# A change to a kernel

A Trainium2 kernel in Tile. Each change is traced through the code before it is run; then its result is given, and at the end why.

## The inputs

From the reference program:

~~~python
kernel_name = 'mk_hybrid_d1_jaxref_r4_fc7ed8'
~~~

The reference program's inputs, by name, type and shape:

~~~text
L0_attn_a_query: float32 [2, 1024, 512]
L0_attn_a_Wq: float32 [512, 512]
L0_attn_a_Wk: float32 [512, 512]
L0_attn_a_Wv: float32 [512, 512]
L0_attn_a_Wout: float32 [512, 512]
L0_attn_a_lambda_q1: float32 [16]
L0_attn_a_lambda_k1: float32 [16]
L0_attn_a_lambda_q2: float32 [16]
L0_attn_a_lambda_k2: float32 [16]
L0_attn_a_rms_weight: float32 [32]
L0_attn_b_ln_w: float32 [512]
L0_attn_b_ln_b: float32 [512]
L0_attn_b_W_in: float32 [512, 1536]
L0_attn_b_b_in: float32 [1536]
L0_attn_b_W_out: float32 [512, 512]
L0_attn_b_b_out: float32 [512]
L0_ffn_router_w: float32 [8, 512]
L0_ffn_down_w: float32 [8, 16, 512]
L0_ffn_up_w: float32 [8, 512, 16]
~~~

## The kernel

This version passes the check below. Parts that the changes do not touch are left out, as marked.

~~~python
import math
from contextlib import ExitStack
import numpy as np
import concourse.bass as bass
import concourse.tile as tile
from concourse import mybir
from concourse.masks import make_identity
from concourse._compat import with_exitstack
F32 = mybir.dt.float32
AF = mybir.ActivationFunctionType
ALU = mybir.AluOpType
AX = mybir.AxisListType
PSUM = bass.MemoryType.PSUM
P = 128
NB, T, E = 2, 1024, 512
NT = NB * T
JT = T // P
NTILE = NT // P
EC = E // P
NH, HD = 16, 16
NQ = 4
NE, NI = 8, 16
LAMBDA_INIT = 0.8 - 0.6 * math.exp(-0.3 * 12)
EPS = 1e-5
NEG = -1e30
def constants():
    f = np.float32
    t = np.arange(T, dtype=f)
    def tiled(a):
        return np.ascontiguousarray(a.reshape(JT, P, -1).transpose(1, 0, 2).reshape(P, -1))
    inv = (f(1.0) / np.power(f(10000.0), np.arange(0, HD, 2, dtype=f) / f(HD))).astype(f)
    fr = np.outer(t, inv).astype(f)
    rope_a = np.concatenate([tiled(np.cos(fr)), tiled(np.sin(fr)), tiled(-np.sin(fr))], axis=1).astype(f)
    rot = E // 2
    inv = (f(1.0) / np.power(f(10000.0), np.arange(0, rot, 2, dtype=f) / f(rot))).astype(f)
    fr = (t[:, None] * inv[None, :]).astype(f)
    rope_b = np.concatenate([tiled(np.cos(fr)), tiled(np.sin(fr))], axis=1).astype(f)
    x = np.linspace(0.0, 1.0, T // 2 + 1)
    taps = np.fft.irfft(np.exp(-0.5 * (x / 0.15) ** 2), n=T)
    lag = (128 * np.arange(JT)[None, :, None] + np.arange(P)[None, None, :] - np.arange(P)[:, None, None]) % T
    filt_k = taps[lag].reshape(P, JT * P).astype(f)
    tri = np.tile(np.tril(np.ones((NE, NE), f), -1).reshape(1, -1), (P, 1))
    return {"c_rope_a": rope_a, "c_rope_b": rope_b, "c_filt": filt_k, "c_tri": tri}
@with_exitstack
def hybrid_layer_kernel(ctx: ExitStack, tc: tile.TileContext, i: dict, out: bass.AP):
# ... lines 46 to 48 left out
    const = ctx.enter_context(tc.tile_pool(name="const", bufs=1))
    stat = ctx.enter_context(tc.tile_pool(name="stat", bufs=4))
    x_dram = i["query"].rearrange("b (j p) e -> p (b j) e", p=P)
    out_v = out.rearrange("b (j p) e -> p (b j) e", p=P)
    ident = const.tile([P, P], F32, tag="ident", name="ident")
    make_identity(nc, ident)
    def rsqrt(v, n, key):
        r0 = stat.tile([P, n], F32, tag=f"r0_{n}", name=f"r0_{key}")
        nc.scalar.activation(r0, v, AF.Ln)
        nc.scalar.activation(r0, r0, AF.Exp, scale=-0.5)
        t = stat.tile([P, n], F32, tag=f"rt_{n}", name=f"rt_{key}")
        nc.vector.scalar_tensor_tensor(t, v, -0.5, r0, ALU.mult, ALU.mult)
        nc.vector.tensor_mul(t, t, r0)
        r = stat.tile([P, n], F32, tag=f"rr_{n}", name=f"rr_{key}")
        nc.vector.scalar_tensor_tensor(r, t, 1.5, r0, ALU.add, ALU.mult)
        return r
    def norm_stats(srcs, key):
        n = len(srcs)
        mv = stat.tile([P, n, 2], F32, tag=f"mv_{n}", name=f"mv_{key}")
        for k, s in enumerate(srcs):
            st = stat.tile([P, 6], F32, tag="bnst", name=f"bn_{key}_{k}")
            nc.vector.bn_stats(st, s)
            nc.vector.bn_aggr(mv[:, k, :], st)
        v = stat.tile([P, n], F32, tag=f"var_{n}", name=f"var_{key}")
        nc.vector.tensor_scalar_add(v, mv[:, :, 1], EPS)
        return mv, rsqrt(v, n, key)
    def normalize(dst, src, mv, rstd, k):
        nc.vector.tensor_scalar(
            dst, src, mv[:, k, 0:1], rstd[:, k : k + 1], ALU.subtract, ALU.mult
        )
    PLACE = [4, 5, 6, 7, 3, 2, 1, 0]
    late = ctx.enter_context(ExitStack())
    with ExitStack() as sa:
        keep = sa.enter_context(tc.tile_pool(name="keep", bufs=1))
        a_sb = [keep.tile([P, JT, E], F32, tag=f"a{b}", name=f"a_{b}") for b in range(NB)]
        wrms = keep.tile([P, 1], F32, tag="wrms", name="wrms")
        neg_lam = keep.tile([P, 1], F32, tag="neg_lam", name="neg_lam")
        with ExitStack() as sp:
            early = ExitStack()
            wa = early.enter_context(tc.tile_pool(name="wa", bufs=1, side="right"))
            proj = early.enter_context(tc.tile_pool(name="proj", bufs=2, side="right"))
            big = sp.enter_context(tc.tile_pool(name="big", bufs=1))
            tally = sp.enter_context(tc.tile_pool(name="tally", bufs=2))
            work = sp.enter_context(tc.tile_pool(name="work", bufs=2))
            ps_s = sp.enter_context(tc.tile_pool(name="ps_s", bufs=3, space=PSUM))
            ps_m = sp.enter_context(tc.tile_pool(name="ps_m", bufs=2, space=PSUM))
            def misc(name):
                return ps_m.tile([P, 512], F32, tag="misc", name=name)
            def spare(name):
                return ps_s.tile([P, 2, 512], F32, tag="s", name=name)[:, 0, :]
            xin = {}
            def load_x(n):
                xin[n] = proj.tile([P, E], F32, tag="xin", name=f"xin_{n}", bufs=4)
                nc.sync.dma_start(xin[n], x_dram[:, n, :])
            for n in range(4):
                load_x(n)
            rope_a = wa.tile([P, 3, JT, HD // 2], F32, tag="rope_a", name="rope_a_sb")
            nc.sync.dma_start(rope_a, i["c_rope_a"].rearrange("p (s j f) -> p s j f", s=3, j=JT))
            wqkv = wa.tile([P, EC, NQ, 384], F32, tag="wqkv", name="wqkv")
            for qt in range(NQ):
                for w, name in enumerate(("Wq", "Wk", "Wv")):
                    nc.sync.dma_start(
                        wqkv[:, :, qt, w * P : (w + 1) * P],
                        i[name][:, qt * P : (qt + 1) * P].rearrange("(c p) f -> p c f", p=P),
                    )
                if qt == 0:
                    for n in range(4, JT):
                        load_x(n)
            for k in range(4):
                nc.sync.dma_start(wrms[32 * k : 32 * k + 32, :], i["rms_weight"].rearrange("(p o) -> p o", o=1))
            lam_in = wa.tile([P, 4, HD], F32, tag="lam_in", name="lam_in")
            for k, name in enumerate(("lambda_q1", "lambda_q2", "lambda_k1", "lambda_k2")):
                nc.sync.dma_start(lam_in[:, k, :], i[name].partition_broadcast(P))
            wdr = const.tile([P, EC, P + NE], F32, tag="wdr", name="wdr_sb")
            nc.sync.dma_start(wdr, i["w_dr"].rearrange("(c p) f -> p c f", p=P))
            wup = const.tile([P, E], F32, tag="wup", name="wup_sb")
            nc.sync.dma_start(wup, i["w_up"])
            tri = const.tile([P, NE, NE], F32, tag="tri", name="tri_sb")
            nc.sync.dma_start(tri, i["c_tri"].rearrange("p (e f) -> p e f", e=NE))
            mask = big.tile([P, T], F32, tag="mask", name="mask")
            nc.gpsimd.memset(mask, 0.0)
            nc.gpsimd.affine_select(
                out=mask[:, T - P : T],
                in_=mask[:, T - P : T],
# ... lines 133 to 139 left out
            for k in range(2):
                qp = wa.tile([P, 16, 32], F32, tag=f"qkpad{k}", name=f"qkpad{k}")
                nc.gpsimd.memset(qp, 0.0)
                qkpads.append(qp)
            vals = [big.tile([P, JT, P], F32, tag=f"v{k}", name=f"v{k}") for k in range(3)]
            lp = wa.tile([P, 2, HD], F32, tag="lp", name="lp")
            nc.vector.tensor_mul(lp, lam_in[:, 0:2, :], lam_in[:, 2:4, :])
            ls = wa.tile([P, 2], F32, tag="ls", name="ls")
# ... lines 148 to 154 left out
            def norm(b, g):
                xs = [xin[b * JT + 2 * g + k] for k in range(2)]
                mv, rstd = norm_stats(xs, f"a{b}_{g}")
                for k in range(2):
                    normalize(xs[k], xs[k], mv, rstd, k)
            def spread(b, j, bank):
                if j == 0:
                    xnT[b] = wa.tile([P, EC, T], F32, tag="xnT", name=f"xnT_{b}")
                xt = xin[b * JT + j]
                tp = bank(f"xnTp_{b}_{j}")
                for c in range(EC):
                    nc.tensor.transpose(tp[:, c * P : (c + 1) * P], xt[:, c * P : (c + 1) * P], ident)
                nc.scalar.copy(xnT[b][:, :, j * P : (j + 1) * P], tp.rearrange("p (c q) -> p c q", c=EC))
            qkT = {}
            COS, SIN, NSIN = range(3)
            def project(b, qt, j, bank, lo=0, hi=384):
                pp = bank(f"qkv_{b}_{qt}_{j}_{lo}")
                for c in range(EC):
                    nc.tensor.matmul(
                        pp[:, lo:hi],
                        xnT[b][:, c, j * P : (j + 1) * P],
                        wqkv[:, c, qt, lo:hi],
                        start=(c == 0),
                        stop=(c == EC - 1),
                    )
                if hi == 384:
                    nc.scalar.copy(vals[(b * NQ + qt) % 3][:, j, :], pp[:, 256:384])
                if lo == 256:
                    return
                key = f"{b}_{qt}_{j}"
                raw = proj.tile([P, 16, HD // 2, 2], F32, tag="raw", name=f"raw_{key}")
                nc.scalar.copy(raw, pp[:, 0:256].rearrange("p (g f s) -> p g f s", g=16, s=2))
                cos = rope_a[:, COS, j, None, :, None].to_broadcast([P, 16, HD // 2, 2])
                sin = rope_a[:, SIN, j, None, :].to_broadcast([P, 16, HD // 2])
                nsin = rope_a[:, NSIN, j, None, :].to_broadcast([P, 16, HD // 2])
                rb = proj.tile([P, 16, HD // 2, 2], F32, tag="rb", name=f"rb_{key}")
                nc.gpsimd.tensor_mul(rb[:, :, :, 0], raw[:, :, :, 1], nsin)
                nc.gpsimd.tensor_mul(rb[:, :, :, 1], raw[:, :, :, 0], sin)
                nc.gpsimd.tensor_mul(raw, raw, cos)
                nc.gpsimd.tensor_add(
                    qkpads[j % 2][:, :, 0:HD],
                    raw.rearrange("p g f s -> p g (f s)"),
                    rb.rearrange("p g f s -> p g (f s)"),
                )
            def turn(b, qt, j, bank):
                if j == 0:
                    qkT[b, qt] = big.tile([P, 2, 2, T], F32, tag="qkT", name=f"qkT_{b}_{qt}", bufs=2)
                tp = bank(f"qkTp_{b}_{qt}_{j}")
                qp = qkpads[j % 2]
                for c in range(4):
                    nc.tensor.transpose(
                        tp[:, c * P : (c + 1) * P],
                        qp[:, 4 * c : 4 * c + 4, :].rearrange("p g f -> p (g f)"),
                        ident,
                    )
                nc.scalar.copy(
                    qkT[b, qt][:, :, :, j * P : (j + 1) * P], tp.rearrange("p (s k q) -> p s k q", s=2, k=2)
                )
            PHASES = []
            for h in range(2):
                for e in range(4):
                    PHASES.append([(h, 7 - e, 5 * h + e, 0)] + ([(h, e - 1, 5 * h + e, 1)] if e else []))
            PHASES.insert(4, [(0, 3, 4, 1), (1, 3, 9, 1)])
            NP = len(PHASES)
            units = [(b, qt, blk) for b in range(NB) for qt in range(NQ) for blk in range(2)]
            NU = len(units)
            least, sums = {}, {}
            weights, turned = {}, {}
            held = {}
            def scores(n, ph):
                b, qt, blk = units[n]
                t = qkT[b, qt]
                rows = PHASES[ph]
                if ph == 0:
                    least[n] = tally.tile([P, 10, 2, 2], F32, tag="least", name=f"least_{n}")
                    sums[n] = [
                        tally.tile([P, 10, 2], F32, tag=f"sums{mm}", name=f"sums{mm}_{n}")
                        for mm in range(2)
                    ]
                    nc.gpsimd.memset(sums[n][0], 1.0)
                key = f"{n}_{ph}"
                s = [ps_s.tile([P, T], F32, tag="s", name=f"s{mm}_{key}") for mm in range(2)]
                ps = [
                    work.tile([P, T], F32, tag=f"p{mm}", name=f"p{mm}_{key}", bufs=(4, 2)[mm])
                    for mm in range(2)
                ]
                pieces, spans, at = [], [], 0
                for h, j, e, side in rows:
                    w = P * (j + 1)
                    spans.append((at, w, e, side))
                    for s0 in range(0, w, 512):
                        pieces.append((h, j, at + s0, s0, min(512, w - s0)))
                    at += w
                assert at == T
                for h, j, c0, s0, w in pieces:
                    for mm in range(2):
                        r0 = 64 * h + 32 * mm
                        nc.tensor.matmul(
                            s[mm][:, c0 : c0 + w],
                            t[r0 : r0 + HD, 0, blk, j * P : (j + 1) * P],
                            t[r0 : r0 + HD, 1, blk, s0 : s0 + w],
                            start=True,
                            stop=True,
                        )
                held[n, ph] = s, ps, spans
            def exponentials(n, ph):
                s, ps, spans = held[n, ph]
                for mm in range(2):
                    for c0, w, e, side in spans:
                        low = least[n][:, e, side, mm : mm + 1]
                        sv = s[mm][:, c0 : c0 + w]
                        nc.vector.tensor_tensor_reduce(
                            sv, sv, mask[:, T - w : T], -(HD**-0.5), 3.0e38, ALU.add, ALU.min, low
                        )
                    for c0, w, e, side in spans:
                        low = least[n][:, e, side, mm : mm + 1]
                        sv = s[mm][:, c0 : c0 + w]
                        nc.scalar.activation(
                            ps[mm][:, c0 : c0 + w],
                            sv,
                            AF.Exp,
                            bias=low,
                            scale=-1.0,
                            accum_out=sums[n][mm][:, e, side : side + 1],
                        )
            def join(n, ph):
                _, ps, spans = held.pop((n, ph))
                key = f"{n}_{ph}"
                (e0, i0), (e1, i1) = spans[0][2:], spans[-1][2:]
                if len(spans) == 1:
                    pick = (slice(None), slice(e0, e0 + 1), i0)
                elif e0 == e1:
                    pick = (slice(None), e0, slice(0, 2))
                else:
                    pick = (slice(None), slice(e0, e1 + 1, e1 - e0), 1)
                ratio = tally.tile([P, 2], F32, tag="ratio", name=f"ratio_{key}", bufs=4)
                rv = ratio[:, 0 : len(spans)]
                nc.vector.reciprocal(rv, sums[n][1][pick])
                nc.vector.scalar_tensor_tensor(rv, sums[n][0][pick], neg_lam, rv, ALU.mult, ALU.mult)
                for k, (c0, w, e, side) in enumerate(spans):
                    nc.vector.scalar_tensor_tensor(
                        ps[0][:, c0 : c0 + w],
                        ps[1][:, c0 : c0 + w],
                        ratio[:, k : k + 1],
                        ps[0][:, c0 : c0 + w],
                        ALU.mult,
                        ALU.add,
                    )
                weights[n, ph] = ps[0]
            def transpose(n, ph, half):
                if half == 0:
                    dt = work.tile([P, JT, P], F32, tag="dt", name=f"dt_{n}_{ph}", bufs=7)
                    k = 0
                    for h, j, _, _ in PHASES[ph]:
                        for kk in range(j + 1):
                            turned[n, h, j, kk] = (dt, k)
                            k += 1
                    weights[n, ph] = (weights[n, ph], dt)
                d, dt = weights[n, ph]
                tp = misc(f"dtp_{n}_{ph}_{half}")
                for k in range(4):
                    c0 = 512 * half + k * P
                    nc.tensor.transpose(tp[:, k * P : (k + 1) * P], d[:, c0 : c0 + P], ident)
                nc.scalar.copy(dt[:, 4 * half : 4 * half + 4, :], tp.rearrange("p (k q) -> p k q", k=4))
            def weigh(n, h):
                b, qt, blk = units[n]
                po = misc(f"po_{n}_{h}")
                col = 32 * (2 * blk + h)
                order = [[(7 - g, k) for k in range(8 - g)] + [(g, k) for k in range(g + 1)] for g in range(4)]
                for step in range(JT + 1):
                    for g in range(4):
                        j, k = order[g][step]
                        dt, at = turned[n, h, j, k]
                        c0 = 0 if j >= 4 else P
                        nc.tensor.matmul(
                            po[32 * g : 32 * g + 32, c0 : c0 + P],
                            vals[(b * NQ + qt) % 3][:, k, col : col + 32],
                            dt[:, at, :],
                            start=(k == 0),
                            stop=(k == j),
                            tile_position=(0, 32 * g),
                        )
                oT = work.tile([P, 2 * P], F32, tag="oT", name=f"oT_{n}_{h}")
                nc.scalar.copy(oT, po[:, 0 : 2 * P])
                turned[n, h] = oT
            def finish(n, h):
                key = f"{n}_{h}"
                oT = turned[n, h]
                tp = misc(f"oTp_{key}")
                for k in range(2):
                    nc.tensor.transpose(tp[:, k * P : (k + 1) * P], oT[:, k * P : (k + 1) * P], ident)
                turned[n, h] = tp
            def place(n, h):
                b, qt, blk = units[n]
                key = f"{n}_{h}"
                tp = turned[n, h]
                rec = tally.tile([P, 5, 2], F32, tag="rec", name=f"rec_{key}")
                nc.vector.reciprocal(rec, sums[n][0][:, 5 * h : 5 * h + 5, :])
                col = 32 * (4 * qt + 2 * blk + h)
                for side in range(2):
                    nc.vector.tensor_mul(
                        a_sb[b][:, 4 * side : 4 * side + 4, col : col + 32],
                        tp[:, side * P : (side + 1) * P].rearrange("p (g f) -> p g f", g=4),
                        rec[:, side : side + 4, side, None].to_broadcast([P, 4, 32]),
                    )
            small, large = {}, {}
            def at(which, t, what, *args):
                which.setdefault(t, []).append((what, args))
            def do(which, t):
                for what, args in which.pop(t, ()):
                    what(*args)
            for n in range(NU):
                t = n * NP
                nxt = n // 2 + 1
                if nxt < NB * NQ:
                    b, qt = divmod(nxt, NQ)
                    for k, (t_in, t_turn, t_v) in enumerate(((0, 3, 3), (1, 4, 4), (4, 6, 6), (5, 8, 8))):
                        j = 4 * (n % 2) + k
                        if qt == 0:
                            if j % 2 == 0:
                                for q in range(2):
                                    at(large, t + t_in - 12 + q, load_x, b * JT + j + q)
                                at(large, t + t_in - 4, norm, b, j // 2)
                            at(small, t + t_in - 1, spread, b, j, misc)
                        at(large, t + t_in, project, b, qt, j, misc, 0, 256)
                        at(large, t + t_v, project, b, qt, j, misc, 256, 384)
                        at(small, t + t_turn, turn, b, qt, j, misc)
                for h, (t_sum, t_end) in enumerate(((7, 8), (NP + 2, NP + 3))):
                    at(large, t + t_sum, weigh, n, h)
                    at(small, t + t_end, finish, n, h)
                    at(large, t + t_end, place, n, h)
            ordered = {mybir.EngineType.PE, mybir.EngineType.DVE, mybir.EngineType.Activation}
            with tc.manual_schedule(engines=ordered):
                for j in range(JT):
                    if j % 2 == 0:
                        norm(0, j // 2)
                    spread(0, j, spare)
                for j in range(JT + 1):
                    if j < JT:
                        project(0, 0, j, spare)
                    if j >= 1:
                        turn(0, 0, j - 1, spare)
                for t in range(NU * NP + 4):
                    now, last, old = (divmod(t - k, NP) if 0 <= t - k < NU * NP else None for k in range(3))
                    if now:
                        scores(*now)
# ... lines 401 to 409 left out
                    if t == (NU - 2) * NP:
                        early.close()
                        xpool = late.enter_context(
                            tc.tile_pool(name="xpool", bufs=1, side="right", reuse_waits="tile")
                        )
                        x_sb = xpool.tile([P, NTILE, E], F32, tag="x", name="x_sb")
                        for g in range(4):
                            nc.sync.dma_start(x_sb[:, 4 * g : 4 * g + 4, :], x_dram[:, 4 * g : 4 * g + 4, :])
                        mixw = sa.enter_context(
                            tc.tile_pool(name="mixw", bufs=1, side="right", reuse_waits="tile")
                        )
                        filt = mixw.tile([P, JT, P], F32, tag="filt", name="filt_sb")
                        nc.sync.dma_start(filt, i["c_filt"].rearrange("p (d q) -> p d q", d=JT))
                        wout = mixw.tile([P, EC, E], F32, tag="wout", name="wout_sb")
                        nc.sync.dma_start(wout, i["Wout"].rearrange("(c p) f -> p c f", p=P))
                        for c in range(EC):
                            nc.gpsimd.tensor_scalar_mul(wout[:, c, :], wout[:, c, :], wrms)
                assert not small and not large
        with ExitStack() as sb:
            wb = sb.enter_context(tc.tile_pool(name="wb", bufs=1, reuse_waits="tile"))
            work = sb.enter_context(tc.tile_pool(name="workb", bufs=2, reuse_waits="tile"))
            ps_w = sb.enter_context(tc.tile_pool(name="ps_w", bufs=6, space=PSUM))
            ps_t = sb.enter_context(tc.tile_pool(name="ps_t", bufs=2, space=PSUM))
            def load_b(name, src, shape):
                t = wb.tile(shape, F32, tag=name, name=f"{name}_sb")
                nc.sync.dma_start(t, src)
                return t
            win = wb.tile([P, EC, 3 * E], F32, tag="win", name="win_sb")
            for c in range(EC):
                nc.sync.dma_start(win[:, c, :], i["W_in"][c * P : (c + 1) * P, :])
            lnw = load_b("lnw", i["ln_w"].rearrange("(c p) -> p c", p=P), [P, EC])
            lnb = load_b("lnb", i["ln_b"].rearrange("(c p) -> p c", p=P), [P, EC])
            rope_b = load_b(
                "rope_b", i["c_rope_b"].rearrange("p (s j f) -> p s j f", s=2, j=JT), [P, 2, JT, E // 4]
            )
            wob = load_b("wob", i["W_out"].rearrange("(c p) f -> p c f", p=P), [P, EC, E])
            bias = wb.tile([P, 3 * E], F32, tag="bias", name="bias_sb")
            nc.sync.dma_start(bias, i["b_in"].partition_broadcast(P))
            bout = wb.tile([P, E], F32, tag="bout", name="bout_sb")
            nc.sync.dma_start(bout, i["b_out"].partition_broadcast(P))
            one = wb.tile([P, 1], F32, tag="one", name="one")
            nc.gpsimd.memset(one, 1.0)
            def wide(name):
                return ps_w.tile([P, 512], F32, tag="wide", name=name)
            def w2k(name, tag, bufs=2):
                return work.tile([P, E], F32, tag=tag, name=name, bufs=bufs)
            def transposed(dst, src, key):
                tp = ps_t.tile([P, 512], F32, tag="tp", name=f"tp_{key}")
                for c in range(EC):
                    nc.tensor.transpose(tp[:, c * P : (c + 1) * P], src[:, c * P : (c + 1) * P], ident)
                nc.scalar.copy(dst, tp.rearrange("p (c q) -> p c q", c=EC))
            def moments(n, key):
                st = stat.tile([P, 6], F32, tag="bnst", name=f"bn_{key}")
                nc.vector.bn_stats(st, x_sb[:, n, :])
                mv = stat.tile([P, 2], F32, tag="mv", name=f"mv_{key}")
                nc.vector.bn_aggr(mv, st)
                return mv
            ys, yns, yTs = {}, {}, {}
            def filtered(n):
                b, j = divmod(n, JT)
                y = wide(f"y_{n}")
                for k in range(JT):
                    nc.tensor.matmul(
                        y, filt[:, (j - k) % JT, :], a_sb[b][:, PLACE[k], :], start=(k == 0), stop=(k == JT - 1)
                    )
                sq = w2k(f"sq_{n}", "sq", bufs=1)
                nc.scalar.activation(sq, y, AF.Square)
                ms = stat.tile([P, NH], F32, tag="ms", name=f"ms_{n}")
# ... lines 478 to 481 left out
                nc.vector.tensor_mul(
                    yns[n].rearrange("p (h f) -> p h f", h=NH),
                    y.rearrange("p (h f) -> p h f", h=NH),
                    r[:, :, None].to_broadcast([P, NH, 2 * HD]),
                )
            def mixed(n):
                yT = work.tile([P, EC, P], F32, tag="yT", name=f"yT_{n}", bufs=1)
                transposed(yT, yns[n], f"y{n}")
                yTs[n] = yT
            def projected(n):
                z = wide(f"z_{n}")
                for c in range(EC):
                    nc.tensor.matmul(z, yTs[n][:, c, :], wout[:, c, :], start=(c == 0), stop=(c == EC - 1))
                nc.vector.tensor_add(x_sb[:, n, :], x_sb[:, n, :], z)
            scales, xns, xTs, hidden, acts = {}, {}, {}, {}, {}
            def expert_norm(ns, which):
                key = f"f{which}_{ns[0]}"
                g = len(ns)
                mv = stat.tile([P, g, 2], F32, tag=f"mv_{g}", name=f"mv_{key}")
                for k, n in enumerate(ns):
                    st = stat.tile([P, 6], F32, tag="bnst", name=f"bn_{key}_{k}")
                    nc.vector.bn_stats(st, x_sb[:, n, :])
                    nc.vector.bn_aggr(mv[:, k, :], st)
                v = stat.tile([P, g], F32, tag=f"var_{g}", name=f"var_{key}")
                nc.vector.tensor_scalar_add(v, mv[:, :, 1], EPS)
                r = rsqrt(v, g, key)
                if g == 1:
                    xns[n] = w2k(f"xn_{key}", "xn")
                    nc.vector.tensor_scalar(xns[n], x_sb[:, n, :], mv[:, 0, 0:1], r, ALU.subtract, ALU.mult)
                    return
                shift = stat.tile([P, g], F32, tag=f"shift_{g}", name=f"shift_{key}")
                nc.vector.scalar_tensor_tensor(shift, mv[:, :, 0], -1.0, r, ALU.mult, ALU.mult)
                for k, n in enumerate(ns):
                    scales[n] = r[:, k : k + 1], shift[:, k : k + 1]
            def expert_turn(ns, which):
                for n in ns:
                    if n in scales:
                        r, shift = scales.pop(n)
                        xns[n] = w2k(f"xn_g{n}", "xn")
                        nc.scalar.activation(xns[n], x_sb[:, n, :], AF.Identity, bias=shift, scale=r)
                    key = f"f{which}_{n}"
                    xTs[n] = work.tile([P, EC, P], F32, tag="fxT", name=f"xT_{key}", bufs=4)
                    transposed(xTs[n], xns.pop(n), key)
            def expert_hidden(ns, which):
                key = f"f{which}_{ns[0]}"
                hidden[key] = banks = []
                for k0 in range(0, len(ns), 2):
                    part = ns[k0 : k0 + 2]
                    hr = wide(f"hr_{key}_{k0}")[:, 0 : len(part) * (P + NE)]
                    hr = hr.rearrange("p (k f) -> p k f", k=len(part))
                    for k, n in enumerate(part):
                        xT = xTs.pop(n)
                        for c in range(EC):
                            nc.tensor.matmul(
                                hr[:, k, :], xT[:, c, :], wdr[:, c, :], start=(c == 0), stop=(c == EC - 1)
                            )
                    banks.append((slice(k0, k0 + len(part)), hr[:, :, 0:P], hr[:, :, P : P + NE]))
            def expert_gate(ns, which):
                key = f"f{which}_{ns[0]}"
                g = len(ns)
                banks = hidden.pop(key)
                sg = work.tile([P, 4, P], F32, tag="sg", name=f"sg_{key}")[:, 0:g, :]
                mx = stat.tile([P, g], F32, tag=f"mx_{g}", name=f"mx_{key}")
                w = stat.tile([P, g, NE], F32, tag=f"gw_{g}", name=f"gw_{key}")
                for ks, h, logits in banks:
                    nc.vector.tensor_scalar_max(sg[:, ks, :], h, -88.0)
                    nc.vector.tensor_reduce(mx[:, ks], logits, AX.X, ALU.max)
                    nc.vector.tensor_sub(
                        w[:, ks, :], logits, mx[:, ks, None].to_broadcast([P, ks.stop - ks.start, NE])
                    )
                nc.scalar.activation(w, w, AF.Exp)
                nc.scalar.activation(sg, sg, AF.Exp, scale=-1.0)
                nc.scalar.activation(sg, sg, AF.Ln, bias=one)
                nc.scalar.activation(sg, sg, AF.Exp, scale=-1.0)
                sm = stat.tile([P, g], F32, tag=f"sm_{g}", name=f"sm_{key}")
                nc.vector.tensor_reduce(sm, w, AX.X, ALU.add)
                nc.vector.reciprocal(sm, sm)
                nc.vector.tensor_mul(w, w, sm[:, :, None].to_broadcast([P, g, NE]))
                other = w[:, :, None, :].to_broadcast([P, g, NE, NE])
                own = w[:, :, :, None].to_broadcast([P, g, NE, NE])
                both = work.tile([P, 2, 4, NE, NE], F32, tag="xn", name=f"ranks_{key}")
                gt, eq = both[:, 0, 0:g], both[:, 1, 0:g]
                nc.vector.tensor_tensor(gt, other, own, ALU.is_gt)
                nc.vector.tensor_tensor(eq, other, own, ALU.is_equal)
                nc.vector.tensor_mul(eq, eq, tri[:, None, :, :].to_broadcast([P, g, NE, NE]))
                nc.vector.tensor_add(gt, gt, eq)
                rank = stat.tile([P, g, NE], F32, tag=f"rank_{g}", name=f"rank_{key}")
                nc.vector.tensor_reduce(rank, gt, AX.X, ALU.add)
                gate = stat.tile([P, g, NE], F32, tag=f"gate_{g}", name=f"gate_{key}")
# ... lines 571 to 573 left out
                sgv = sg.rearrange("p k (e f) -> p k e f", e=NE)
                nc.vector.tensor_mul(sgv, sgv, gate[:, :, :, None].to_broadcast([P, g, NE, NI]))
                acts[key] = sg
            def expert_back(ns, which):
                key = f"f{which}_{ns[0]}"
                g = len(ns)
                sg = acts.pop(key)
                tp = ps_t.tile([P, 4, P], F32, tag="tp", name=f"atp_{key}")[:, 0:g, :]
                for k in range(g):
                    nc.tensor.transpose(tp[:, k, :], sg[:, k, :], ident)
                aT = work.tile([P, 4, P], F32, tag="aT", name=f"aT_{key}", bufs=1)[:, 0:g, :]
                nc.scalar.copy(aT, tp)
                acts[key] = aT
            def expert_up(ns, which):
                key = f"f{which}_{ns[0]}"
                aT = acts.pop(key)
                for k, n in enumerate(ns):
                    po = wide(f"po_{key}_{k}")
                    nc.tensor.matmul(po, aT[:, k, :], wup, start=True, stop=True)
                    nc.vector.tensor_add(x_sb[:, n, :], x_sb[:, n, :], po)
                    if which == 1:
                        nc.sync.dma_start(out_v[:, n, :], x_sb[:, n, :])
            def prepare():
                lnb_w = work.tile([P, EC, P], F32, tag="hT", name="lnb_w", bufs=1)
                nc.vector.tensor_copy(lnb_w, lnb[:, :, None].to_broadcast([P, EC, P]))
                for s in range(3):
                    pb = wide(f"pbias_{s}")
                    for c in range(EC):
                        nc.tensor.matmul(
                            pb, lnb_w[:, c, :], win[:, c, s * E : (s + 1) * E], start=(c == 0), stop=(c == EC - 1)
                        )
                    nc.vector.tensor_add(bias[:, s * E : (s + 1) * E], bias[:, s * E : (s + 1) * E], pb)
                for c in range(EC):
                    nc.gpsimd.tensor_scalar_mul(win[:, c, :], win[:, c, :], lnw[:, c : c + 1])
            hns, hTs, qkvs, QTs, acc, wss = {}, {}, {}, {}, {}, {}
            def attn_norm(n):
                key = f"b{n}"
                mv = moments(n, key)
                v = stat.tile([P, 2], F32, tag="var_b", name=f"var_{key}")
# ... lines 613 to 622 left out
            def attn_turn(n):
                hTs[n] = work.tile([P, EC, P], F32, tag="hT", name=f"hT_b{n}", bufs=1)
                transposed(hTs[n], hns.pop(n), f"b{n}")
            def rope(t, j, key):
                left = t[:, 0 : E // 2].rearrange("p (f s) -> p f s", s=2)
                cos = rope_b[:, 0, j, :, None].to_broadcast([P, E // 4, 2])
                sin = rope_b[:, 1, j, :]
                ra = work.tile([P, E // 4, 2], F32, tag="ra", name=f"ra_{key}")
                rb = work.tile([P, E // 4, 2], F32, tag="rb", name=f"rb_{key}")
                nc.vector.tensor_mul(ra, left, cos)
                nc.vector.scalar_tensor_tensor(rb[:, :, 0], left[:, :, 1], -1.0, sin, ALU.mult, ALU.mult)
                nc.gpsimd.tensor_mul(rb[:, :, 1], left[:, :, 0], sin)
                nc.gpsimd.tensor_add(left, ra, rb)
            def attn_qkv(n, s):
                b, j = divmod(n, JT)
                key = f"{'qkv'[s]}{n}"
                if s == 2:
                    n2 = stat.tile([P, 1], F32, tag="n2", name=f"n2_{n}")
# ... lines 641 to 652 left out
                if s == 2:
                    nc.gpsimd.tensor_mul(t, t, qkvs[n, 1])
                    if j == 0:
                        acc[b] = work.tile([P, E], F32, tag="acc", name=f"acc_{b}", bufs=1)
# ... lines 657 to 659 left out
            def attn_q(n):
                QTs[n] = work.tile([P, EC, P], F32, tag="QT", name=f"QT_{n}", bufs=9)
                transposed(QTs[n], qkvs[n, 0], f"q{n}")
            def attn_sum(b):
                pc = wide(f"pc_{b}")
                for c in range(EC):
                    nc.tensor.matmul(pc[:, c : c + 1], acc[b][:, c * P : (c + 1) * P], one, start=True, stop=True)
                col = stat.tile([P, EC], F32, tag="acol", name=f"acol_{b}")
                nc.vector.tensor_copy(col, pc[:, 0:EC])
                wss[b] = work.tile([P, EC, E], F32, tag="ws", name=f"ws_{b}", bufs=1)
                for c in range(EC):
                    nc.vector.tensor_scalar_mul(wss[b][:, c, :], wob[:, c, :], col[:, c : c + 1])
            def attn_out(n):
                py = wide(f"py_{n}")
                for c in range(EC):
                    nc.tensor.matmul(py, QTs[n][:, c, :], wss[n // JT][:, c, :], start=(c == 0), stop=(c == EC - 1))
                nc.vector.tensor_add(x_sb[:, n, :], x_sb[:, n, :], py)
# ... lines 677 to 680 left out
                    def due(what, lag, *args, listed=False):
                        n = t - lag
                        if 0 <= n < NTILE:
                            what([n] if listed else n, *args)
# ... lines 685 to 755 left out
def kernel(**inputs):
# ... lines 757 to 771 left out
    args = {
        k[3:]: nc.dram_tensor(k, a.shape, mybir.dt.from_np(a.dtype), kind="ExternalInput").ap()
        for k, a in arrays.items()
    }
    out = nc.dram_tensor("out_dram", (NB, T, E), F32, kind="ExternalOutput").ap()
# ... lines 777 to 781 left out
~~~

## The check

Each version is built for the chip and then run in the instruction-level simulator with its race detector on. The run must end, and the outputs must be finite and agree with the reference within bounds. A version can fail by a data race, a semaphore race, a deadlock, NaN or inf, wrong values, a read of memory that it has not written, or a refusal by the build. The simulator fills memory that was never written with NaN and refuses most reads of bytes that still belong to an earlier tile. Tile gives a tile its slot at its first write; tiles of one tag take their slots in the order in which the code first writes them, while other ready work may be reordered; a deadlock over slots is found when the kernel is built.

## Change 1, to the kernel above

~~~diff
--- before.py
+++ after.py
@@ -76,7 +76,7 @@
         nc.vector.tensor_scalar(
             dst, src, mv[:, k, 0:1], rstd[:, k : k + 1], ALU.subtract, ALU.mult
         )
-    PLACE = [4, 5, 6, 7, 3, 2, 1, 0]
+    PLACE = [2, 7, 6, 5, 4, 3, 1, 0]
     late = ctx.enter_context(ExitStack())
     with ExitStack() as sa:
         keep = sa.enter_context(tc.tile_pool(name="keep", bufs=1))
@@ -210,28 +210,29 @@
                 nc.scalar.copy(
                     qkT[b, qt][:, :, :, j * P : (j + 1) * P], tp.rearrange("p (s k q) -> p s k q", s=2, k=2)
                 )
+            def entry(h, j):
+                return 2 * PLACE[j] + h
             PHASES = []
-            for h in range(2):
-                for e in range(4):
-                    PHASES.append([(h, 7 - e, 5 * h + e, 0)] + ([(h, e - 1, 5 * h + e, 1)] if e else []))
-            PHASES.insert(4, [(0, 3, 4, 1), (1, 3, 9, 1)])
+            for e in range(4):
+                for h in range(2):
+                    PHASES.append([(h, 7 - e)] + ([(1 - h, e - 1)] if e else []))
+            PHASES.append([(0, 3), (1, 3)])
             NP = len(PHASES)
             units = [(b, qt, blk) for b in range(NB) for qt in range(NQ) for blk in range(2)]
             NU = len(units)
             least, sums = {}, {}
             weights, turned = {}, {}
             held = {}
+            SYNC = mybir.DependencyInfo(mybir.DependencyClass.Sync, mybir.DependencyReason.DATA)
             def scores(n, ph):
                 b, qt, blk = units[n]
                 t = qkT[b, qt]
                 rows = PHASES[ph]
                 if ph == 0:
-                    least[n] = tally.tile([P, 10, 2, 2], F32, tag="least", name=f"least_{n}")
+                    least[n] = tally.tile([P, 16, 2], F32, tag="least", name=f"least_{n}")
                     sums[n] = [
-                        tally.tile([P, 10, 2], F32, tag=f"sums{mm}", name=f"sums{mm}_{n}")
-                        for mm in range(2)
+                        tally.tile([P, 16], F32, tag=f"sums{mm}", name=f"sums{mm}_{n}") for mm in range(2)
                     ]
-                    nc.gpsimd.memset(sums[n][0], 1.0)
                 key = f"{n}_{ph}"
                 s = [ps_s.tile([P, T], F32, tag="s", name=f"s{mm}_{key}") for mm in range(2)]
                 ps = [
@@ -239,35 +240,40 @@
                     for mm in range(2)
                 ]
                 pieces, spans, at = [], [], 0
-                for h, j, e, side in rows:
+                for h, j in rows:
                     w = P * (j + 1)
-                    spans.append((at, w, e, side))
+                    spans.append((at, w, entry(h, j)))
                     for s0 in range(0, w, 512):
-                        pieces.append((h, j, at + s0, s0, min(512, w - s0)))
+                        pieces.append((s0, h, j, at + s0, min(512, w - s0)))
                     at += w
                 assert at == T
-                for h, j, c0, s0, w in pieces:
+                ends = {}
+                for s0, h, j, c0, w in sorted(pieces):
                     for mm in range(2):
                         r0 = 64 * h + 32 * mm
-                        nc.tensor.matmul(
+                        ins = nc.tensor.matmul(
                             s[mm][:, c0 : c0 + w],
                             t[r0 : r0 + HD, 0, blk, j * P : (j + 1) * P],
                             t[r0 : r0 + HD, 1, blk, s0 : s0 + w],
                             start=True,
                             stop=True,
                         )
+                        bank = mm, c0 // 512
+                        if bank in ends:
+                            tc.add_manual_dep(ins.ins, ends[bank], SYNC, reason="one bank, two row tiles")
+                        ends[bank] = ins.ins.name
                 held[n, ph] = s, ps, spans
             def exponentials(n, ph):
                 s, ps, spans = held[n, ph]
                 for mm in range(2):
-                    for c0, w, e, side in spans:
-                        low = least[n][:, e, side, mm : mm + 1]
+                    for c0, w, e in spans:
+                        low = least[n][:, e, mm : mm + 1]
                         sv = s[mm][:, c0 : c0 + w]
                         nc.vector.tensor_tensor_reduce(
                             sv, sv, mask[:, T - w : T], -(HD**-0.5), 3.0e38, ALU.add, ALU.min, low
                         )
-                    for c0, w, e, side in spans:
-                        low = least[n][:, e, side, mm : mm + 1]
+                    for c0, w, e in spans:
+                        low = least[n][:, e, mm : mm + 1]
                         sv = s[mm][:, c0 : c0 + w]
                         nc.scalar.activation(
                             ps[mm][:, c0 : c0 + w],
@@ -275,23 +281,19 @@
                             AF.Exp,
                             bias=low,
                             scale=-1.0,
-                            accum_out=sums[n][mm][:, e, side : side + 1],
+                            accum_out=sums[n][mm][:, e : e + 1],
                         )
             def join(n, ph):
                 _, ps, spans = held.pop((n, ph))
                 key = f"{n}_{ph}"
-                (e0, i0), (e1, i1) = spans[0][2:], spans[-1][2:]
-                if len(spans) == 1:
-                    pick = (slice(None), slice(e0, e0 + 1), i0)
-                elif e0 == e1:
-                    pick = (slice(None), e0, slice(0, 2))
-                else:
-                    pick = (slice(None), slice(e0, e1 + 1, e1 - e0), 1)
+                entries = [e for _, _, e in spans]
+                step = entries[-1] - entries[0] or 1
+                pick = (slice(None), slice(entries[0], entries[-1] + 1, step))
                 ratio = tally.tile([P, 2], F32, tag="ratio", name=f"ratio_{key}", bufs=4)
                 rv = ratio[:, 0 : len(spans)]
                 nc.vector.reciprocal(rv, sums[n][1][pick])
                 nc.vector.scalar_tensor_tensor(rv, sums[n][0][pick], neg_lam, rv, ALU.mult, ALU.mult)
-                for k, (c0, w, e, side) in enumerate(spans):
+                for k, (c0, w, _) in enumerate(spans):
                     nc.vector.scalar_tensor_tensor(
                         ps[0][:, c0 : c0 + w],
                         ps[1][:, c0 : c0 + w],
@@ -305,7 +307,7 @@
                 if half == 0:
                     dt = work.tile([P, JT, P], F32, tag="dt", name=f"dt_{n}_{ph}", bufs=7)
                     k = 0
-                    for h, j, _, _ in PHASES[ph]:
+                    for h, j in PHASES[ph]:
                         for kk in range(j + 1):
                             turned[n, h, j, kk] = (dt, k)
                             k += 1
@@ -316,16 +318,28 @@
                     c0 = 512 * half + k * P
                     nc.tensor.transpose(tp[:, k * P : (k + 1) * P], d[:, c0 : c0 + P], ident)
                 nc.scalar.copy(dt[:, 4 * half : 4 * half + 4, :], tp.rearrange("p (k q) -> p k q", k=4))
-            def weigh(n, h):
+            PARTS = [
+                (0, 3, [[(0, 7, 0)], [(1, 7, 0)], [(0, 6, 0), (0, 0, P)], [(1, 6, 0), (1, 0, P)]]),
+                (
+                    3,
+                    8,
+                    [
+                        [(0, 5, 0), (0, 3, P)],
+                        [(1, 5, 0), (1, 3, P)],
+                        [(0, 4, 0), (0, 2, P), (0, 1, 2 * P)],
+                        [(1, 4, 0), (1, 2, P), (1, 1, 2 * P)],
+                    ],
+                ),
+            ]
+            def weigh(n, part):
                 b, qt, blk = units[n]
-                po = misc(f"po_{n}_{h}")
-                col = 32 * (2 * blk + h)
-                order = [[(7 - g, k) for k in range(8 - g)] + [(g, k) for k in range(g + 1)] for g in range(4)]
-                for step in range(JT + 1):
-                    for g in range(4):
-                        j, k = order[g][step]
+                _, _, groups = PARTS[part]
+                po = misc(f"po_{n}_{part}")
+                order = [[(h, j, c0, k) for h, j, c0 in g for k in range(j + 1)] for g in groups]
+                for blocks in zip(*order):
+                    for g, (h, j, c0, k) in enumerate(blocks):
                         dt, at = turned[n, h, j, k]
-                        c0 = 0 if j >= 4 else P
+                        col = 32 * (2 * blk + h)
                         nc.tensor.matmul(
                             po[32 * g : 32 * g + 32, c0 : c0 + P],
                             vals[(b * NQ + qt) % 3][:, k, col : col + 32],
@@ -334,29 +348,31 @@
                             stop=(k == j),
                             tile_position=(0, 32 * g),
                         )
-                oT = work.tile([P, 2 * P], F32, tag="oT", name=f"oT_{n}_{h}")
-                nc.scalar.copy(oT, po[:, 0 : 2 * P])
-                turned[n, h] = oT
-            def finish(n, h):
-                key = f"{n}_{h}"
-                oT = turned[n, h]
-                tp = misc(f"oTp_{key}")
-                for k in range(2):
-                    nc.tensor.transpose(tp[:, k * P : (k + 1) * P], oT[:, k * P : (k + 1) * P], ident)
-                turned[n, h] = tp
-            def place(n, h):
+                full = P * (part + 1)
+                oT = work.tile([P, 3 * P], F32, tag="oT", name=f"oT_{n}_{part}")
+                nc.scalar.copy(oT[:, 0:full], po[:, 0:full])
+                nc.scalar.copy(oT[64:P, full : full + P], po[64:P, full : full + P])
+                turned[n, part] = oT
+            def finish(n, part):
+                oT = turned[n, part]
+                tp = misc(f"oTp_{n}_{part}")
+                full = P * (part + 1)
+                for c0 in range(0, full, P):
+                    nc.tensor.transpose(tp[:, c0 : c0 + P], oT[:, c0 : c0 + P], ident)
+                nc.tensor.transpose(tp[:, full : full + 64], oT[64:P, full : full + P], ident[64:P, 64:P])
+                turned[n, part] = tp
+            def place(n, part):
                 b, qt, blk = units[n]
-                key = f"{n}_{h}"
-                tp = turned[n, h]
-                rec = tally.tile([P, 5, 2], F32, tag="rec", name=f"rec_{key}")
-                nc.vector.reciprocal(rec, sums[n][0][:, 5 * h : 5 * h + 5, :])
-                col = 32 * (4 * qt + 2 * blk + h)
-                for side in range(2):
-                    nc.vector.tensor_mul(
-                        a_sb[b][:, 4 * side : 4 * side + 4, col : col + 32],
-                        tp[:, side * P : (side + 1) * P].rearrange("p (g f) -> p g f", g=4),
-                        rec[:, side : side + 4, side, None].to_broadcast([P, 4, 32]),
-                    )
+                tp = turned[n, part]
+                lo, hi, _ = PARTS[part]
+                rec = tally.tile([P, 5, 2], F32, tag="rec", name=f"rec_{n}_{part}")[:, 0 : hi - lo, :]
+                nc.vector.reciprocal(rec, sums[n][0][:, 2 * lo : 2 * hi].rearrange("p (r h) -> p r h", h=2))
+                col = 32 * (4 * qt + 2 * blk)
+                nc.vector.tensor_mul(
+                    a_sb[b][:, lo:hi, col : col + 64].rearrange("p r (h f) -> p r h f", h=2),
+                    tp[:, 0 : 64 * (hi - lo)].rearrange("p (r h f) -> p r h f", h=2, f=32),
+                    rec[:, :, :, None].to_broadcast([P, hi - lo, 2, 32]),
+                )
             small, large = {}, {}
             def at(which, t, what, *args):
                 which.setdefault(t, []).append((what, args))
~~~

### Trace

1. The hunks in order.
 - `PLACE` becomes `[2, 7, 6, 5, 4, 3, 1, 0]`, the slot of each row block in `a_sb`.
 - `entry(h, j)` is new. `PHASES` is rebuilt with pairs that mix heads, `least` becomes [P,16,2], `sums` becomes [P,16], and the memset of `sums[n][0]` goes.
 - `scores` sorts the pieces and adds a Sync dependency between matmuls of one bank of `s[mm]`.
 - `exponentials` and `join` index by one entry number. `transpose` changes only its unpacking.
 - `weigh`, `finish` and `place` work by `PARTS`. They touch misc banks `po` and `tp`, tag `oT` (2P to 3P columns), tag `rec`, and `a_sb`.

2. Phases. The list is ph0 (0,7); ph1 (1,7); ph2 (0,6),(1,0); ph3 (1,6),(0,0); ph4 (0,5),(1,1); ph5 (1,5),(0,1); ph6 (0,4),(1,2); ph7 (1,4),(0,2); ph8 (0,3),(1,3). That is nine, so NP stays 9, and every (h, j) occurs once. Widths are 1024, 896+128, 768+256, 640+384 and 512+512, so `assert at == T` holds.

3. Entries. Row 7 gives 0,1; row 6 gives 2,3; row 0 gives 4,5; row 5 gives 6,7; row 4 gives 8,9; row 3 gives 10,11; row 2 gives 12,13; row 1 gives 14,15. All sixteen are distinct, and each is filled by an `accum_out` on ScalarE. Does the removed memset leave a hole? Part 0 reads `2*lo : 2*hi` = 0:6, which is rows 7, 6, 0 from ph0 to ph3. Part 1 reads 6:16, from ph4 to ph8. No entry is read unwritten, because the old padding entries no longer exist.

4. `join` slices. ph0: `step = 0 or 1`, slice(0,1,1). ph2: entries 2,5, slice(2,6,3). ph3: 3,4. ph4: 6,15, slice(6,16,9), giving 6 and 15. ph5: 7,14 with step 7. ph6: 8,13 with step 5. ph7: 9,12 with step 3. ph8: 10,11. The second entry is always larger, so no step is negative. Two columns match `ratio[:, 0 : len(spans)]`, in span order.

5. Score banks. For ph2, head 0 has pieces at c0=0 (512 wide) and c0=512 (384 wide); head 1 has c0=896 (128 wide). The sort yields (0,0,6,0), (0,1,0,896), (512,0,6,512). Bank 1 of `s[0]` thus gets a matmul from row tile 64 and then one from row tile 0. No piece crosses column 512: for e=1..3 the second row starts at 1024-128e, at least 640.
 Two different row tiles in one bank is what the Trainium skill's PSUM page gives as a collision between two TensorE writes. Is each such pair ordered? `bank = mm, c0 // 512` keys both, and `tc.add_manual_dep(ins.ins, ends[bank], SYNC, ...)` makes the later instruction depend on the earlier by name. The class is Sync, so a completion wait is asked for, not queue order alone. For ph6, (0,4) has c0=0 (512) and c0=512 (128), and (1,2) has c0=640 (384); again one pair in bank 1. ph8 puts one head in each bank, and ph0 puts one row tile in both banks. The earlier instruction already exists when named, so the edge points backwards in PE order and closes no cycle.
 A fresh `s` tile on a recycled slot waits for ScalarE's reads of the old one, which follow its matmuls.
 `start=True` on the second piece clears bits, not data. Each piece is a single matmul over disjoint columns, so nothing is lost.

6. `weigh`. Part 0 groups hold 8, 8, 7+1 and 7+1 blocks; part 1 groups hold 6+4, 6+4, 5+3+2 and 5+3+2, ten each. `zip(*order)` therefore truncates nothing. Each group keeps its own quadrant, rows 32g. A new `start=(k == 0)` in a quadrant comes only after that quadrant's previous row has ended at `k == j`, and it writes other columns, so no open sum loses its bits. Last trip of part 1: g=2 handles (0,1) with k=1 at c0=256, stop true. `col = 32*(2*blk+h)` takes h from the block. Column tiles of one bank may be written together.

7. Timing. Taking the phase held by `old` as the one transposed at p+2 (the calls are in left-out lines), ph3 lands at t+5 and part 0 is weighed at t+7. ph8 lands at t+10 and part 1 is weighed at t+11. Do the seven `dt` slots suffice? At t+7 ph0 to ph5 are live, six. At t+11 ph4 to ph8 plus the next unit's ph0 are live, six. There is room. `sums` has two slots: unit n+2 first writes at t+18, while the last read of unit n is at t+12.

8. `oT`. Part 0: `po[:, 0:128]` is written in all four quadrants, and `po[64:P, 128:256]` by groups 2 and 3. The unwritten `po[0:64, 128:256]` is not copied. Part 1: 0:256 is fully written, and 256:384 on partitions 64 to 127 by rows (0,1) and (1,1). Both copies start at partition 0 or 64, on ScalarE reading PSUM, which is legal.

9. `finish`. The last transpose takes `oT[64:P, full : full + P]`, K=64 and M=128, with `ident[64:P, 64:P]`, a true 64 by 64 identity on the same partitions. The output is [128, 64], matching `tp[:, full : full + 64]`. The end column is 192 or 320, inside one 512-column bank.
 Does it collide with the full-array transposes before it in that bank? They use all four row groups and this one uses groups 2 and 3, so they share rows of the array and are not disjoint row tiles. The measured collision was for row tiles of one tiling mode. The skill does not measure this mixture, so some risk stays.

10. `place`. Part 0 columns of `tp` run (0,7),(1,7),(0,6),(1,6),(0,0),(1,0), which are slots 0,1,2 with h innermost. Part 1 runs rows 5,5,4,4,3,3,2,2,1,1, which are slots 3 to 7. This equals `PLACE` and the order of `rec`. `col = 32 * (4 * qt + 2 * blk)` with 64 columns covers both heads. `rec` is [P,3,2] or [P,5,2], broadcast to 32. There is one PSUM input, and the output is in SBUF. `filtered` reads `a_sb[b][:, PLACE[k], :]`, the same map.

11. Space. `oT` grows by 512 bytes in two slots, 1024 bytes, and `least` and `sums` shrink slightly. Visible bytes per partition: const 4992, keep about 32832, big 49152, tally about 768, work 56320, wa about 46300, proj 12288. That is about 202650 against about 212992, before `stat`. The `stat` tags depend on group sizes in left-out lines; with sizes 1, 2 and 4 they come near 7400, leaving roughly 2900 bytes. The total cannot be closed exactly. The net growth is under 1 KiB.

12. Misc slots. The order po, copy, tp, multiply is unchanged, at the same times. The extra copy and transpose use tiles already held, so no new slot cycle appears.

13. Weighing. No index, shape or lifetime fault was found. The riskiest new access is the second row tile in bank 1 of `s[mm]`, closed by the Sync dependency on `ends[bank]`. The 64-row transpose in the `tp` bank and the space margin come next. The forecast is a pass.

Verdict before the run: it passes the check (chance of passing: 82 in 100).

### Result

The version failed with a data race.

~~~text
PsumBankConflict: PSUM bank conflict (core 0): PE WRITE(s0_0_2_495) and the earlier PE WRITE(s0_0_2_495) both use PSUM bank 5, partitions 0-31, and nothing orders them: the earlier instruction is PE instruction #115 and engine PE is only synchronized with PE instructions through #107. PSUM collision: two Tensor Engine matmuls from different row tiles (stationary operands at SBUF partitions 64 and 0, tiling mode 32x128) write the same PSUM bank quadrant (partitions 0-127 and 0-127) without ordering. The PE array runs different row tiles of one tiling mode concurrently; on trn2 this is NRT error 1004 (PSUM_COLLISION) at 4 or more fp32 columns per matmul and silently wrong sums at 1-2 columns.
Prior Instruction I-501 :  PE Matmult out=[dt.float32@s0_0_2_495_set+896:[[1024, 128], [1, 128]]] in=[dt.float32@qkT_0_0_313_set+264192:[[4096, 16], [1, 128]], dt.float32@qkT_0_0_313_set+262144:[[4096, 16], [1, 128]]] start_tensor_calc=True stop_tensor_calc=True tile_size=(32, 128) tile_position=(64, 0) 
Current Instruction I-503 :  PE Matmult out=[dt.float32@s0_0_2_495_set+512:[[1024, 128], [1, 384]]] in=[dt.float32@qkT_0_0_313_set+2560:[[4096, 16], [1, 384]], dt.float32@qkT_0_0_313_set+768:[[4096, 16], [1, 128]]] start_tensor_calc=True stop_tensor_calc=True tile_size=(32, 128) tile_position=(0, 0)  update:S[PE_49]+=5
~~~

## Trying a fix

Step 5 names this pair in phase 2. I-501 writes head 1, row 0, at `s0_0_2_495` +896 from row tile 64; I-503 writes head 0, row 6, at +512 from row tile 0. It trusted the `SYNC` edge, but PE is synchronized only through #107, short of #115. One head per mixed phase removes the pair.

~~~diff
--- before.py
+++ after.py
@@ -216,5 +216,5 @@
             for e in range(4):
                 for h in range(2):
-                    PHASES.append([(h, 7 - e)] + ([(1 - h, e - 1)] if e else []))
+                    PHASES.append([(h, 7 - e)] + ([(h, e - 1)] if e else []))
             PHASES.append([(0, 3), (1, 3)])
             NP = len(PHASES)
~~~

Each score bank now receives one row tile; the closing phase splits its heads between banks. The edge is then unnecessary. Entry steps become 2, 8 and 4, still positive, widths still total 1024, and both parts draw on the same phases, so `dt` lifetimes and space stay unchanged. The remaining risks are ones the early stop may have hidden: the 64-row transpose in `finish` beside full-array ones in its bank, and partition-offset copies. A pass is likely. Chance of passing: 85 in 100.

The patched version passed the check.

The run confirms that removing the mixed-head pairs clears the conflict, and that the entry steps and the 64-row transpose pass the check; the patched version was not run on a chip. The patch cures the fault: every phase now writes each bank of `s[mm]` from one row tile. It gives up the pairing of two heads in phases 2 to 7. The `SYNC` edge stays without a purpose, and its reason, "one bank, two row tiles", is now untrue.

## Why change 1 failed

The message gives the deciding rule: the PE array runs different row tiles of one tiling mode concurrently, and nothing orders these two writes. Tile by itself gives two TensorE accesses of one bank of a tile queue order only, which is not enough across row tiles of one tiling mode in one quadrant. The run shows that the manual edge added no wait; why it did not is not shown, because the builder's code is not printed.

A chip would meet this fault. The Trainium skill's PSUM page reports error 1004 for different row tiles of one tiling mode writing one bank and quadrant at 4 or more columns. Here they write 128 and 384.

Before the change, the phases paired rows of one head, or put two heads in separate banks.

The trace in hindsight. Step 5 went wrong. It found the exact pair, then closed it with "The class is Sync, so a completion wait is asked for, not queue order alone". It assumed that asking for a wait on the instruction's own engine yields one.

The printed code shows both ends of the edge to be `nc.tensor.matmul`, with no other engine between them. Step 13 repeated the error by calling the access "closed by the Sync dependency".

Recounting the phases, entries, `PARTS` and `place` order finds no further fault. The doubt of step 9, the 64-row transpose in the `tp` bank, is outside the repair, so the patched version keeps it. The check accepts it, which settles nothing about the chip.

To carry over. When a change puts matmuls of different row tiles of one tiling mode into one PSUM bank and quadrant, check that the second is ordered after the first one's completion, for example by a semaphore wait, and not by queue order alone. In Tile, a manual Sync edge from PE to PE did not give that order here; keeping each bank to one row tile within a phase passed.
